# A change to a kernel

A Trainium2 kernel in raw Bass. Each change is traced through the code before it is run; then its result is given, and at the end why.

## The inputs

From the reference program:

~~~python
kernel_name = 'mk_xattn_ffn_d1_seqx_r8_a23d23'
~~~

The reference program's inputs, by name, type and shape:

~~~text
x: float32 [32, 64, 128]
ctx_1024: float32 [32, 64, 128]
fside_BxSx3_0: float32 [32, 64, 3]
L0_xattn_Wq: float32 [128, 128]
L0_xattn_bq: float32 [128]
L0_xattn_Wk: float32 [128, 128]
L0_xattn_bk: float32 [128]
L0_xattn_Wv: float32 [128, 128]
L0_xattn_bv: float32 [128]
L0_xattn_Wo: float32 [128, 128]
L0_xattn_bo: float32 [128]
L0_xattn_dist_emb: float32 [33, 16]
L0_ffn_gate_wi: float32 [128, 512]
L0_ffn_gate_bi: float32 [512]
L0_ffn_gate_wo: float32 [512, 128]
L0_ffn_gate_bo: float32 [128]
L0_ffn_exp_wi: float32 [8, 128, 512]
L0_ffn_exp_bi: float32 [8, 512]
L0_ffn_exp_wo: float32 [8, 512, 128]
L0_ffn_exp_bo: float32 [8, 128]
~~~

## The kernel

This version passes the check below. Parts that the changes do not touch are left out, as marked.

~~~python
from contextlib import ExitStack
import numpy as np
import concourse.bass as bass
from concourse import mybir
F32 = mybir.dt.float32
BF16 = mybir.dt.bfloat16
I32 = mybir.dt.int32
U32 = mybir.dt.uint32
ALU = mybir.AluOpType
ACT = mybir.ActivationFunctionType
AX = mybir.AxisListType
P = 128
# ... lines 13 to 17 left out
CAND = 32
CAP = 128
PRODUCTS = [(0, 0), (0, 1), (0, 2), (1, 0), (1, 1), (2, 0)]
def build(nc, x, ctx_in, pos, Wq, bq, Wk, bk, Wv, bv, Wo, bo, emb, g_wi, g_bi, g_wo, g_bo, e_wi, e_bi, e_wo, e_bo, out):
    B, L, D = x.shape
# ... lines 23 to 25 left out
    T = B * L // P
    F = g_wi.shape[1]
    FC = F // P
    E = e_wi.shape[0]
    NG = 4
    TG = T // NG
# ... lines 32 to 43 left out
    NC = T * CAND // P
    XWW = 3 * D + 4 * E
# ... lines 46 to 48 left out
    with st:
# ... lines 50 to 53 left out
        def sem(name):
# ... lines 55 to 70 left out
        gbo_b = sb("gbo_b", [P, D], F32)
# ... lines 72 to 78 left out
        XW = sb("XW", [P, T, XWW], BF16)
# ... lines 80 to 126 left out
        G1 = sb("G1", [P, T, P], BF16)
        GT1 = sb("GT1", [P, T, P], BF16)
        XC = sb("XC", [P, NC, XWW], BF16)
        OC = sb("OC", [P, NC, D], F32)
        OCr = sb("OCr", [P, NC, D], F32)
        OC3 = sb("OC3", [P, 3, NC, D], BF16)
        G2 = sb("G2", [P, NC, SLOTS], BF16)
# ... lines 134 to 137 left out
        LG = sb("LG", [P, TG, D], F32)
        v8 = sb("v8", [P, T, 8], F32)
        i8 = sb("i8", [P, T, 8], U32)
        i2f = sb("i2f", [P, T, 2], F32)
        vs = sb("vs", [P, T], F32)
        w2 = sb("w2", [P, T, 2], F32)
        eq = sb("eq", [P, 2, T, E], F32)
        we = sb("we", [P, 2, T, E], F32)
        Wt = sb("Wt", [P, T, E], F32)
        Wr = sb("Wr", [P, T, E], F32)
# ... lines 148 to 151 left out
        slot = sb("slot", [P, NC, E], F32)
        GT2 = sb("GT2", [P, NC, E, P], BF16)
        XG = sb("XG", [P, SLOTS], F32)
        he = sb("he", [P, 2, FC, CAP], F32)
        hr = sb("hr", [P, 2, FC, CAP], F32)
        SE = sb("SE", [P, E, FC, CAP], F32)
        eb_exp = sb("eb_exp", [P, E, FC], F32)
        eb_lin = sb("eb_lin", [P, E, FC], F32)
        memc = sb("memc", [P, NC, E], BF16)
        wsl = sb("wsl", [P, E], F32)
        Yr = sb("Yr", [P, 2, 2, D], F32)
        Y3 = sb("Y3", [P, 3, E, D], BF16)
        pair = [st.enter_context(nc.psum_tensor(f"pair{i}", [P, 1024], F32)) for i in range(4)]
        bank = [pair[i // 2][:, 512 * (i % 2):512 * (i % 2) + 512] for i in range(8)]
        SPS = [bank[0], bank[1], bank[2], bank[3]]
        PTP = [bank[4], bank[5]]
        OPS, MPS = bank[6], bank[7]
        YB = [OPS, MPS, PTP[1], OPS]
        NY = len(YB)
        d_pos, bins_done, d_binw, oh_done, q_parts, k_parts, s_mm, pool_c = map(sem, (
            "d_pos", "bins_done", "d_binw", "oh_done", "q_parts", "k_parts", "s_mm", "pool_c"))
        pool_const, d_out, var_done, rstd_done, d_small, xn_done, xb_done = map(sem, (
            "pool_const", "d_out", "var_done", "rstd_done", "d_small", "xn_done", "xb_done"))
        var2_done, rstd2_done, d_watt, d_tab, ct_tr, k_mm, v_mm, ct_ev = map(sem, (
            "var2_done", "rstd2_done", "d_watt", "d_tab", "ct_tr", "k_mm", "v_mm", "ct_ev"))
        k_hi, v_ev, xt_tr, q_mm, xt_ev, q_hi, bcol_ready, df_done = map(sem, (
            "k_hi", "v_ev", "xt_tr", "q_mm", "xt_ev", "q_hi", "bcol_ready", "df_done"))
        f_done, sq_done, d2_clamped, sqrt_done, near_done, edge_done, ge_done, d_gate = map(sem, (
            "f_done", "sq_done", "d2_clamped", "sqrt_done", "near_done", "edge_done", "ge_done", "d_gate"))
        d_ew, ao_tr, wo_mm, aot_ev, sub_done, exp_done, pv_mm, p_tr = map(sem, (
            "d_ew", "ao_tr", "wo_mm", "aot_ev", "sub_done", "exp_done", "pv_mm", "p_tr"))
        pt_ev, n2_tr, n2_ev, consts2, h_mm, sg_done, cnt_done, xc_mm = map(sem, (
            "pt_ev", "n2_tr", "n2_ev", "consts2", "h_mm", "sg_done", "cnt_done", "xc_mm"))
        xc_ev, g1_tr, xg_mm, xg_ev, g2_tr, gt2_ev, eh_mm = map(sem, (
            "xc_ev", "g1_tr", "xg_mm", "xg_ev", "g2_tr", "gt2_ev", "eh_mm"))
        se_done, he_done, dve_c, bd_zero, wq_scaled, k_r, q_r, bd_ready = map(sem, (
            "se_done", "he_done", "dve_c", "bd_zero", "wq_scaled", "k_r", "q_r", "bd_ready"))
        x2_done, mv2_done, n2_done, ao_done, lg_mm, lg_ev, rank_mm, cnt_half = map(sem, (
            "x2_done", "mv2_done", "n2_done", "ao_done", "lg_mm", "lg_ev", "rank_mm", "cnt_half"))
        dve_outer, g1_done, slot_mm, dve_inner, g2_done, ws_mm = map(sem, (
            "dve_outer", "g1_done", "slot_mm", "dve_inner", "g2_done", "ws_mm"))
        wsl_done, hr_done, y_mm, yb_done, y3_done, sc_mm, oc3_done = map(sem, (
# ... lines 194 to 201 stand in the diff
        d_cx = [sem(f"d_cx{g}") for g in range(NG)]
        d_x = [sem(f"d_x{g}") for g in range(NG)]
        x_back = [sem(f"x_back{q}") for q in range(NC)]
        d_bb = [sem(f"d_bb{i}") for i in range(4)]
        d_part = {s: [sem(f"d_{s}part{i}") for i in range(2)] for s in "qk"}
        d_stack = {s: [sem(f"d_{s}stack{i}") for i in range(2)] for s in "qk"}
        STORES = 3
        STACKS = {"k": 2, "q": 1}
        def chain(eng, s, first=0):
            n = [0]
            def link(ins):
                n[0] += 1
                ins.then_inc(s, 1)
                eng.wait_ge(s, first + n[0])
            return link, n
# ... lines 217 to 221 left out
        tiles = lambda g: slice(TG * g, TG * (g + 1))
        block = st.enter_context(nc.Block())
        @block.sync
        def _(sp):
            sp.dma_start(posq[:, :, :], pos.rearrange("b l c -> (b l) c").rearrange("(t p) c -> p t c", p=P)).then_inc(d_pos, 16)
            for b2 in range(2):
                src = pos.rearrange("(t b) k c -> b t (k c)", b=2)[b2:b2 + 1]
                sp.dma_start(posk[b2 * L:(b2 + 1) * L].rearrange("p t k c -> p t (k c)"),
                             src.broadcast_to([L, T, L * 3])).then_inc(d_pos, 16)
            for g in range(NG):
# ... lines 232 to 236 left out
            def spread_bins(t):
# ... lines 238 to 241 left out
                sp.dma_start(BB[:, t % 4, :], bins_dram[t].rearrange("j i b m -> j (i b m)").unsqueeze(1).broadcast_to([JB, NB, IB * P])
                             ).then_inc(d_bb[t % 4], 16)
            def store_parts(s, g):
                sp.wait_ge({"q": q_parts, "k": k_parts}[s], g + 1)
                now = slice(GTOK * g, GTOK * (g + 1))
                dst, src = part_dram[s][:, :, now], parts[s][:, g % 2]
                for first, last in ((0, 3), (3, 5), (5, 6)):
                    if s == "k":
                        take = src[:, 0:last - first, :]
                    else:
                        i = PRODUCTS[first][0]
                        take = src[:, i:i + 1, :].broadcast_to([P, last - first, GTOK])
                    sp.dma_start(dst[:, first:last, :], take).then_inc(d_part[s][g % 2], 16)
            def stack_parts(s, g):
# ... lines 256 to 258 left out
                now = slice(GTOK * g, GTOK * (g + 1))
# ... lines 260 to 281 left out
            for t in range(4, T):
# ... lines 283 to 289 left out
                if t == TG + 2:
# ... lines 291 to 293 left out
                    sp.dma_start(gbo_b[:, :], row(g_bo).broadcast_to([P, D])).then_inc(d_gate, 16)
# ... lines 295 to 302 left out
            for g in range(NG):
                sp.wait_ge(x_back[g], outer)
                sp.dma_start(out_dram[:, tiles(g), :], X[:, tiles(g), :]).then_inc(d_out, 16)
            sp.wait_ge(d_out, 16 * NG)
        @block.gpsimd
        def _(pool):
# ... lines 309 to 330 left out
            nc.gpsimd.tensor_tensor(rstd[:, :], vare[:, :], half_neg[:, :], ALU.pow).then_inc(rstd_done, 1)
            pool.wait_ge(rstd_done, 1)
            link(nc.gpsimd.memset(lower[:, :], 1.0))
            link(nc.gpsimd.affine_select(out=lower[:, :], in_=lower[:, :], compare_op=ALU.is_gt, fill=0.0,
                                         base=0, pattern=[[1, P]], channel_multiplier=-1))
            link(nc.gpsimd.memset(ones_bf[:, :], 1.0))
            link(nc.gpsimd.iota(slot_iota[:, :], [[1, CAP]], base=0, channel_multiplier=0, allow_small_or_imprecise_dtypes=True))
            link(nc.gpsimd.iota(exp_iota[:, :], [[1, E]], base=0, channel_multiplier=0, allow_small_or_imprecise_dtypes=True))
            nc.gpsimd.tensor_copy(ident_bf[:, :], ident[:, :]).then_inc(pool_const, 1)
            pool.wait_ge(pool_const, 5)
            pool.wait_ge(d_bo, 16)
            pool.wait_ge(xn_done, NG)
            nc.gpsimd.tensor_tensor(X[:, :, :], X[:, :, :], bo_b[:, :].unsqueeze(1).broadcast_to([P, T, D]), ALU.add).then_inc(xb_done, 1)
            pool.wait_ge(xb_done, 1)
            for g in range(NG):
                pool.wait_ge(var2_done, g + 1)
# ... lines 347 to 352 stand in the diff
            act.dma_start(tab_last[:, :], emb[NB:NB + 1, :].broadcast_to([P, H])).then_inc(d_tab, 16)
            act.dma_start(base_f[:, 0].rearrange("p h c -> p (h c)"), emb[NB:NB + 1, :].broadcast_to([BR, H])).then_inc(d_tab, 16)
            for g in range(NG):
                act.dma_start(CX[:, tiles(g), :], cx_dram[:, tiles(g), :]).then_inc(d_cx[g], 16)
                if g == 0:
                    for i, w in ((1, Wk), (2, Wv)):
                        act.dma_start(w_att[:, i, :], w).then_inc(d_watt, 16)
                    for i, v in enumerate((bq, bk, bv)):
                        act.dma_start(bcols[:, i:i + 1], col(v)).then_inc(d_small, 16)
            for i, w in ((0, Wq), (3, Wo)):
                act.dma_start(w_att[:, i, :], w).then_inc(d_watt2, 16)
            act.dma_start(bo_b[:, :], row(bo).broadcast_to([P, D])).then_inc(d_bo, 16)
            def base_values(a, c):
                nc.scalar.activation(QS[PR_ROWS:KR, a, c:c + 2, :], base_m[:, c:c + 2].unsqueeze(2).broadcast_to([BR, 2, GTOK]),
                                     ACT.Copy).then_inc(base_rows, 1)
            def evac_ct(g):
# ... lines 369 to 372 left out
                nc.scalar.activation(CT[:, g % 2, :].rearrange("p (b i j) -> p b i j", b=BG, j=JB),
                                     PTP[g % 2][:, :].rearrange("p (b j i) -> p b i j", b=BG, j=JB), ACT.Copy).then_inc(ct_ev, 1)
            def k_first(g):
# ... lines 376 to 378 left out
                nc.scalar.activation(parts["k"][:, g % 2, 0, :], bank[g][:, :], ACT.Identity, bias=bcols[:, 1:2]).then_inc(k_hi, 1)
            def values(g):
                act.wait_ge(v_mm, g + 1)
                for h2 in range(2):
                    q = slice(h2 * L, (h2 + 1) * L)
                    nc.scalar.activation(VD[q, BG * g:BG * (g + 1), :, h2 * HD:(h2 + 1) * HD],
                                         (OPS, MPS)[g % 2][q, :].rearrange("p (b c d) -> p b c d", b=BG, c=HP), ACT.Copy).then_inc(v_ev, 1)
# ... lines 386 to 398 left out
            def evac_xt(g):
# ... lines 400 to 402 left out
                nc.scalar.activation(XT[:, g % 2, :], PTP[g % 2][:, :], ACT.Copy).then_inc(xt_ev, 1)
            def q_first(g):
# ... lines 405 to 407 left out
                nc.scalar.activation(parts["q"][:, g % 2, 0, :], bank[g][:, :], ACT.Identity, bias=bcols[:, 3:4]).then_inc(q_hi, 1)
# ... lines 409 to 443 left out
            def aot(t):
# ... lines 445 to 447 left out
                nc.scalar.activation(AOT[:, t % 2, :], MPS[:, 0:P], ACT.Identity, bias=bcols[:, 2:3]).then_inc(aot_ev, 1)
            def first_part(g):
                act.wait_ge(n2_done, g + 1)
                nc.scalar.activation(XW[:, tiles(g), 0:D], XN2[:, tiles(g), :], ACT.Copy).then_inc(p0_done, 1)
            def second_part(g):
                act.wait_ge(x2r_done, g + 1)
                nc.scalar.activation(XW[:, tiles(g), D:2 * D], x2r[:, :, :], ACT.Copy).then_inc(p1_done, 1)
            def evac_n2(g):
# ... lines 456 to 458 left out
                nc.scalar.activation(XN2T[:, GTOK * g:GTOK * (g + 1)], PTP[g % 2][:, :], ACT.Copy).then_inc(n2_ev, 1)
            for t in range(T):
# ... lines 461 to 464 left out
                for half in range(2):
                    act.wait_ge(p_tr, 2 * t + half + 1)
                    nc.scalar.activation(PT[:, t % 2, 4 * half:4 * half + 4, :].rearrange("p c n -> p (c n)"),
                                         PTP[half][:, :], ACT.Copy).then_inc(pt_ev, 1)
# ... lines 469 to 481 left out
            for g in range(NG):
                for c in range(FC):
# ... lines 484 to 487 left out
                    nc.scalar.activation(GE[:, n % 2, :], SPS[n % 4][:, :], ACT.Exp, bias=gb_exp[:, c:c + 1])
                    nc.scalar.activation(GR[:, n % 2, :], SPS[n % 4][:, :], ACT.Relu, bias=gbi[:, c:c + 1]).then_inc(ge_done, 1)
                    if g == 0 and c == 1:
                        aot(T - 1)
                    if c == FC - 2 and g < NG - 1:
                        evac_n2(g + 1)
                if 1 <= g < NG - 1:
# ... lines 495 to 499 left out
            for i in range(2):
                nc.scalar.activation(w_eo[:, 4 * i:4 * i + 4], w_eo[:, 4 * i:4 * i + 4], ACT.Copy, scale=SELU_SCALE).then_inc(eo_scaled, 1)
            for i in range(2):
                act.wait_ge(eb_mm, i + 1)
                nc.scalar.activation(ebo_rows[0:1, 4 * i:4 * i + 4, :].rearrange("a e h -> a (e h)"), SPS[2 + i][0:1, :], ACT.Copy).then_inc(eb_row, 1)
# ... lines 505 to 508 left out
            with act.Fori(0, outer) as ro:
                for q in range(NC):
                    act.wait_ge(xc_mm, ro * NC + q + 1)
                    nc.scalar.activation(XC[:, q, :], bank[q][:, 0:XWW], ACT.Copy).then_inc(xc_ev, 1)
                for half in range(2):
                    act.wait_ge(g1_tr, ro * 2 + half + 1)
                    nc.scalar.activation(GT1[:, half * (T // 2):(half + 1) * (T // 2), :].rearrange("p t n -> p (t n)"),
                                         PTP[half][:, :].bitcast(BF16), ACT.Copy).then_inc(gt1_ev, 1)
                with act.Fori(ro * inner, ro * inner + inner) as k:
                    for i in range(2):
                        act.wait_ge(xg_mm, k * 2 + i + 1)
                        nc.scalar.activation(XG[:, i * 512:(i + 1) * 512], (OPS, MPS)[i][:, :], ACT.Copy).then_inc(xg_ev, 1)
                    def weigh(i):
# ... lines 522 to 527 left out
                        last.then_inc(y0_done, 1)
                    for e in range(E):
# ... lines 530 to 532 left out
                        h = bank[e % 4]
# ... lines 534 to 542 left out
        def _(dve):
# ... lines 544 to 547 left out
            nc.vector.tensor_tensor(df, posq[:, :, :].unsqueeze(2).broadcast_to([P, T, L, 3]), posk, ALU.subtract).then_inc(df_done, 1)
            for g in range(NG):
# ... lines 550 to 552 left out
                if g == 1:
                    dve.wait_ge(d_small, 48)
                    nc.vector.tensor_scalar(bcols[:, 3:4], bcols[:, 0:1], SC, None, ALU.mult).then_inc(bcol_ready, 1)
# ... lines 556 to 559 left out
            nc.vector.tensor_scalar(vare[:, :], mv[:, :, 1], EPS, None, ALU.add).then_inc(var_done, 1)
            dve.wait_ge(d_watt2, 32)
            nc.vector.tensor_scalar(w_q[:, :], w_att[:, 0, :], SC, None, ALU.mult).then_inc(wq_scaled, 1)
            dve.wait_ge(sq_done, 1)
            link(nc.vector.tensor_tensor(d2, df[:, :, :, 0], df[:, :, :, 1], ALU.add))
            link(nc.vector.tensor_tensor(d2, d2, df[:, :, :, 2], ALU.add))
            nc.vector.tensor_scalar(d2, d2, 1e-30, 1e30, ALU.max, ALU.min).then_inc(d2_clamped, 1)
            def split(s, g, first_step=False):
# ... lines 568 to 570 left out
                nc.vector.scalar_tensor_tensor(out=rest[:, :], in0=bank[g][:, :], scalar=bias, in1=p3[:, 0, :],
                                               op0=ALU.add, op1=ALU.subtract).then_inc(done_r, 1)
# ... lines 573 to 575 left out
            def split_end(s, g):
# ... lines 577 to 580 left out
                nc.vector.tensor_tensor(p3[:, 2, :], rest[:, :], p3[:, 1, :], ALU.subtract).then_inc(done, 1)
                dve.wait_ge(done, g + 1)
            def shifts(ts):
                return nc.vector.scalar_tensor_tensor(out=shift[:, ts], in0=mv[:, ts, 0], scalar=-1.0, in1=rstd[:, ts], op0=ALU.mult, op1=ALU.mult)
            dve.wait_ge(rstd_done, 1)
            shifts(slice(0, T)).then_inc(shift_done, 1)
# ... lines 587 to 589 left out
            link(nc.vector.tensor_scalar(dv, dv, NB / MAX_DIST, float(NB), ALU.mult, ALU.min))
            nc.vector.tensor_scalar(rt, dv, 2.0 ** 23, -2.0 ** 23, ALU.add, ALU.add).then_inc(near_done, 1)
            dve.wait_ge(d_tab, 48)
            link(nc.vector.tensor_tensor(tab[:, :], tab[:, :], tab_last[:, :], ALU.subtract))
            link(nc.vector.tensor_copy(tab_h[:, 0], tab[:, :]))
            link(nc.vector.tensor_tensor(tab_r[:, :], tab[:, :], tab_h[:, 0], ALU.subtract))
            link(nc.vector.tensor_copy(tab_h[:, 1], tab_r[:, :]))
            link(nc.vector.tensor_tensor(tab_h[:, 2], tab_r[:, :], tab_h[:, 1], ALU.subtract))
            dve.wait_ge(bd_zero, 1)
            for j in range(JB):
                q = slice(NB * j, NB * (j + 1))
# ... lines 601 to 603 left out
            nc.vector.tensor_tensor(binv[:, :, :], rt, dv, ALU.subtract).then_inc(bins_done, 1)
# ... lines 605 to 608 left out
            link(nc.vector.tensor_tensor(base_f[:, 1, 1, :], odd_even[:, :, 1], odd_even[:, :, 0], ALU.subtract))
            for s in range(3):
                link(nc.vector.tensor_copy(base_s[:, s], base_f[:, 1]))
                if s < 2:
                    link(nc.vector.tensor_tensor(base_f[:, 1], base_f[:, 1], base_s[:, s], ALU.subtract))
            dve.wait_ge(pool_const, 1)
            link(nc.vector.memset(base_m[:, :], 0.0))
            for r in range(BR):
                last = nc.vector.scalar_tensor_tensor(out=base_m[:, :], in0=base_s[:, r % 3, r // 3], scalar=ident[PR_ROWS:KR, PR_ROWS + r:PR_ROWS + r + 1],
                                                      in1=base_m[:, :], op0=ALU.mult, op1=ALU.add)
# ... lines 619 to 629 left out
            def parts2(g):
                dve.wait_ge(p0_done, g + 1)
                nc.vector.tensor_tensor(x2r[:, :, :], XN2[:, tiles(g), :], XW[:, tiles(g), 0:D], ALU.subtract).then_inc(x2r_done, 1)
            def parts2_end(g):
                dve.wait_ge(x2r_done, g + 1)
                dve.wait_ge(p1_done, g + 1)
                nc.vector.tensor_tensor(XW[:, tiles(g), 2 * D:3 * D], x2r[:, :, :], XW[:, tiles(g), D:2 * D], ALU.subtract).then_inc(p2_done, 1)
                dve.wait_ge(p2_done, g + 1)
            def after_attention(r, t):
                if r is not None:
                    dve.wait_ge(wo_mm, r + 1)
                    nc.vector.tensor_tensor(X[:, r, :], X[:, r, :], MPS[:, P:2 * P], ALU.add).then_inc(x2_done, 1)
                if t is not None:
                    dve.wait_ge(pv_mm, t + 1)
                    o = OPS[:, 0:HP * VW].rearrange("p (c w) -> p c w", w=VW)
                    nc.vector.reciprocal(rsum[:, :].rearrange("p (c h) -> p c h", h=2), o[:, :, 2 * HD:VW]).then_inc(rsum_done, 1)
# ... lines 646 to 648 left out
                if t is not None:
# ... lines 650 to 652 left out
                    nc.vector.tensor_tensor(AO[:, t % 2, :].rearrange("p (c h d) -> p c h d", c=HP, h=2),
                                            o[:, :, 0:2 * HD].rearrange("p c (h d) -> p c h d", h=2),
                                            rsum[:, :].rearrange("p (c h) -> p c h", h=2).unsqueeze(3).broadcast_to([P, HP, 2, HD]),
                                            ALU.mult).then_inc(ao_done, 1)
                if r is not None:
                    dve.wait_ge(stats_done, r + 1)
                    nc.vector.bn_aggr(mv[:, r, :], stats[:, r, :]).then_inc(mv2_done, 1)
                    if r % TG == TG - 1:
                        dve.wait_ge(mv2_done, r + 1)
                        g = r // TG
                        nc.vector.tensor_scalar(vare[:, tiles(g)], mv[:, tiles(g), 1], EPS, None, ALU.add).then_inc(var2_done, 1)
# ... lines 664 to 671 left out
            for t in range(T):
# ... lines 673 to 679 left out
                nc.vector.tensor_tensor(PR[:, t % 2].rearrange("p h (i k) -> p h i k", i=2), rows,
                                        mx[:, t % 2].unsqueeze(2).unsqueeze(3).broadcast_to([P, H, 2, L // 2]), ALU.subtract).then_inc(sub_done, 1)
                if t + 2 < T:
                    one_hot(t + 2)
                if t >= 1:
                    after_attention(t - 2 if t >= 2 else None, t - 1)
                if t == 0:
                    split_end("q", NG - 1)
                if t >= 6 and t % TG == 2:
                    shifts2(t // TG - 1)
                if 7 <= t < T - 1 and t % TG == 3:
                    parts2(t // TG - 1)
                if t >= 8 and t % TG == 0:
                    parts2_end(t // TG - 2)
                if t == 9:
                    dve.wait_ge(d_gate, 64)
                    nc.vector.tensor_scalar(w_go[:, :, :], w_go[:, :, :], SELU_SCALE, None, ALU.mult)
                    nc.vector.tensor_scalar(gb_exp[:, :], gbi[:, :], float(np.log(SELU_ALPHA)), None, ALU.add).then_inc(consts2, 1)
# ... lines 698 to 714 stand in the diff
                link(nc.vector.tensor_copy(i2f[:, ts, :], i8[:, ts, 0:2]))
                for k_ in range(2):
                    last = nc.vector.tensor_tensor(eq[:, k_, ts], i2f[:, ts, k_:k_ + 1].broadcast_to([P, T, E]), e_(exp_iota), ALU.is_equal)
                link(last)
# ... lines 719 to 729 stand in the diff
                    dve.wait_ge(ge_done, n + 1)
                    if c == 0 and g >= 2:
                        dve.wait_ge(lg_mm, g - 1)
                    nc.vector.scalar_tensor_tensor(out=SG[:, g % 2, c, :], in0=GE[:, n % 2, :], scalar=SELU_ALPHA,
# ... lines 734 to 739 stand in the diff
                    dve.wait_ge(gb_ready, 1)
                    shifts2(NG - 1)
                    parts2(NG - 2)
                    dve.wait_ge(d_ew, 16 * (2 * E + 2))
                    nc.vector.tensor_scalar(eb_lin[:, :, :], ebi[:, :, :], -SELU_ALPHA, None, ALU.add)
# ... lines 745 to 757 stand in the diff
            link(nc.vector.tensor_scalar(rank[:, :], Ub[:, :], -FAR, FAR, ALU.mult, ALU.add))
            dve.wait_ge(rank_mm, 1)
            link(nc.vector.tensor_tensor(rank[:, :], rank[:, :], MPS[:, T * E:T * E + T], ALU.add))
            nc.vector.reduce_max(cnt[:, 0:1], MPS[:, T * E + T:T * E + 2 * T], AX.X)
            link(nc.vector.reduce_sum(cnt[:, 2:], MPS[:, 0:T * E].rearrange("p (t e) -> p e t", e=E), AX.X))
            link(nc.vector.reduce_max(cnt[:, 1:2], cnt[:, 2:], AX.X))
            nc.vector.tensor_scalar(cnt[:, 0:1], cnt[:, 0:1], float(CAND - 1), float(CAND), ALU.add, ALU.max)
            link(nc.vector.tensor_scalar(cnt[:, 1:2], cnt[:, 1:2], float(CAP - 1), float(CAP), ALU.add, ALU.max))
            link(nc.vector.tensor_scalar(cnt[:, 1:2], cnt[:, 1:2], float(MAXRI * CAP), None, ALU.min))
# ... lines 767 to 778 stand in the diff
            inner = dve.value_load(cnt_i[0:1, 1:2], min_val=1, max_val=MAXRI)
            OSTEPS, ISTEPS = 10, 2
            dve.wait_ge(g1_zero, 1)
            with dve.Fori(0, outer) as ro:
                olink, on = chain(dve, dve_outer, ro * OSTEPS)
                for j in range(TG):
                    last = nc.vector.tensor_tensor(G1[:, j::TG, j * CAND:(j + 1) * CAND],
                                                   rank[:, j::TG].unsqueeze(2).broadcast_to([P, NC, CAND]),
                                                   slot_iota[:, 0:CAND].unsqueeze(1).broadcast_to([P, NC, CAND]), ALU.is_equal)
                last.then_inc(g1_done, 1)
                dve.wait_ge(g1_done, ro + 1)
                olink(nc.vector.tensor_scalar(rank[:, :], rank[:, :], -float(CAND), None, ALU.add))
                olink(nc.vector.memset(OC[:, :, :], 0.0))
                dve.wait_ge(mem_mm, ro + 1)
                nc.vector.tensor_copy(memc[:, :, :], OPS[:, 0:NC * E].rearrange("p (q e) -> p q e", e=E)).then_inc(mem_ev, 1)
                dve.wait_ge(mem_ev, ro + 1)
                olink(nc.vector.tensor_scalar(slot[:, :, :], memc[:, :, :], -FAR, FAR, ALU.mult, ALU.add))
                dve.wait_ge(slot_mm, ro + 1)
                olink(nc.vector.tensor_tensor(slot[:, :, :], slot[:, :, :], MPS[:, 0:NC * E].rearrange("p (q e) -> p q e", e=E), ALU.add))
                with dve.Fori(ro * inner, ro * inner + inner) as k:
                    ilink, inn = chain(dve, dve_inner, k * ISTEPS)
                    for q in range(NC):
                        last = nc.vector.tensor_tensor(G2[:, q, :].rearrange("p (e s) -> p e s", e=E),
                                                       slot[:, q, :].unsqueeze(2).broadcast_to([P, E, CAP]),
                                                       slot_iota[:, :].unsqueeze(1).broadcast_to([P, E, CAP]), ALU.is_equal)
                        last.then_inc(g2_done, 1)
                    dve.wait_ge(g2_done, k * NC + NC)
                    ilink(nc.vector.tensor_scalar(slot[:, :, :], slot[:, :, :], -float(CAP), None, ALU.add))
                    def evac_gt2(q):
                        dve.wait_ge(g2_tr, k * NC + q + 1)
                        nc.vector.tensor_copy(GT2[:, q].rearrange("p e n -> p (e n)"), PTP[q % 2][:, :].bitcast(BF16)).then_inc(gt2_ev, 1)
                    def selu(e):
                        dve.wait_ge(he_done, k * E + e + 1)
                        for c in range(FC // 2, FC):
                            last = nc.vector.tensor_scalar(hr[:, e % 2, c, :], bank[e % 4][:, c * CAP:(c + 1) * CAP],
                                                           eb_lin[:, e, c:c + 1], -SELU_ALPHA, ALU.add, ALU.max)
                        last.then_inc(hr_done, 1)
                        dve.wait_ge(hr_done, k * E + e + 1)
                        nc.vector.scalar_tensor_tensor(out=SE[:, e], in0=he[:, e % 2], scalar=SELU_ALPHA, in1=hr[:, e % 2],
                                                       op0=ALU.min, op1=ALU.add).then_inc(se_done, 1)
                    def weigh_rest(i):
                        dve.wait_ge(y0_done, k * NY + i + 1)
                        for j in range(2):
                            e = 2 * i + j
                            last = nc.vector.scalar_tensor_tensor(out=Yr[:, i % 2, j], in0=YB[i][:, j * D:(j + 1) * D], scalar=wsl[:, e:e + 1],
                                                                  in1=Y3[:, 0, e, :], op0=ALU.mult, op1=ALU.subtract)
                        last.then_inc(yr_done, 1)
                        dve.wait_ge(yr_done, k * NY + i + 1)
                        es = slice(2 * i, 2 * i + 2)
                        nc.vector.tensor_copy(Y3[:, 1, es], Yr[:, i % 2]).then_inc(yb_done, 1)
                        dve.wait_ge(yb_done, k * NY + i + 1)
                        nc.vector.tensor_tensor(Y3[:, 2, es], Yr[:, i % 2], Y3[:, 1, es], ALU.subtract).then_inc(y3_done, 1)
# ... lines 831 to 833 left out
                    nc.vector.reduce_sum(wsl[:, :], OPS[:, 0:3 * E].rearrange("p (e s) -> p e s", s=3), AX.X).then_inc(wsl_done, 1)
# ... lines 835 to 844 left out
                    ilink(nc.vector.tensor_tensor(OC[:, :, :], OC[:, :, :], bank[4][:, :].rearrange("p (q h) -> p q h", q=NC), ALU.add))
                    assert inn[0] == ISTEPS, inn
                for i in range(2):
                    qs = slice(2 * i, 2 * i + 2)
                    olink(nc.vector.tensor_copy(OC3[:, 0, qs], OC[:, qs, :]))
                    olink(nc.vector.tensor_tensor(OCr[:, qs, :], OC[:, qs, :], OC3[:, 0, qs], ALU.subtract))
                    olink(nc.vector.tensor_copy(OC3[:, 1, qs], OCr[:, qs, :]))
                    nc.vector.tensor_tensor(OC3[:, 2, qs], OCr[:, qs, :], OC3[:, 1, qs], ALU.subtract).then_inc(oc3_done, 1)
                for q in range(NC):
                    dve.wait_ge(back_mm, ro * NC + q + 1)
                    nc.vector.tensor_tensor(X[:, tiles(q), :], X[:, tiles(q), :], bank[q][:, :].rearrange("p (t h) -> p t h", t=TG), ALU.add).then_inc(x_back[q], 1)
                for q in range(NC):
# ... lines 857 to 859 left out
        def _(pe):
            mm, tr = nc.tensor.matmul, nc.tensor.transpose
            def ctx_transposes(g):
# ... lines 863 to 865 left out
                for u in range(TG):
                    last = tr(PTP[g % 2][:, u * P:(u + 1) * P], CX[:, TG * g + u, :], ident[:, :])
                last.then_inc(ct_tr, 1)
            def project_kv(g):
                pe.wait_ge(ct_ev, g + 1)
                mm(bank[g][:, :], w_att[:, 1, :], CT[:, g % 2, :], start=True, stop=True).then_inc(k_mm, 1)
# ... lines 872 to 874 left out
                for b in range(BG):
                    for h2 in range(2):
                        last = mm((OPS, MPS)[g % 2][h2 * L:(h2 + 1) * L, b * L:(b + 1) * L],
# ... lines 878 to 883 left out
            for g in range(NG):
                project_kv(g)
                if g + 2 < NG:
                    ctx_transposes(g + 2)
            def x_transposes(g):
# ... lines 889 to 891 left out
                else:
                    pe.wait_ge(ct_ev, NG)
                for u in range(TG):
                    last = tr(PTP[g % 2][:, u * P:(u + 1) * P], XN[:, g % 2, u, :], ident[:, :])
                last.then_inc(xt_tr, 1)
            def project_q(g):
                pe.wait_ge(xt_ev, g + 1)
                pe.wait_ge(k_r, g + 1)
                mm(bank[g][:, :], w_q[:, :], XT[:, g % 2, :], start=True, stop=True).then_inc(q_mm, 1)
# ... lines 901 to 904 left out
            def biases(t):
# ... lines 906 to 913 left out
                for i in range(IB):
                    ih, i8_ = i // 8, i % 8
                    o = SPS[two + ih][:, :].rearrange("p (h i j) -> p i h j", h=H, i=8)[:, i8_]
                    for s in range(3):
                        mm(o, OH[:, t % 2, i * P:(i + 1) * P], BD[:, s], start=(i8_ == 0 and s == 0), stop=False, skip_group_check=True)
            def scores(t):
# ... lines 920 to 925 left out
                for b2 in range(2):
                    q0 = (t % TG) * P + b2 * L
                    for c in range(HP):
                        for ih in range(2):
                            last = mm(SPS[two + ih][b2 * L:(b2 + 1) * L, c * L:(c + 1) * L],
# ... lines 931 to 934 left out
            def p_transposes(t):
                pe.wait_ge(exp_done, t + 1)
                for half in range(2):
                    if t >= 1:
                        pe.wait_ge(pt_ev, 2 * (t - 1) + half + 1)
                    else:
                        pe.wait_ge(xt_ev, NG)
                    for c in range(4):
                        cc = 4 * half + c
                        last = tr(PTP[half][:, c * P:(c + 1) * P], PR[:, t % 2, 2 * cc:2 * cc + 2, :].rearrange("p h k -> p (h k)"), ident[:, :])
                    last.then_inc(p_tr, 1)
            def p_v(t):
                if t >= 1:
                    pe.wait_ge(ao_done, t)
                else:
                    pe.wait_ge(v_ev, 2 * NG)
                for c in range(HP):
                    if c % 4 == 0:
                        pe.wait_ge(pt_ev, 2 * t + c // 4 + 1)
                    for b2 in range(2):
                        last = mm(OPS[b2 * L:(b2 + 1) * L, c * VW:(c + 1) * VW], PT[:, t % 2, c, b2 * L:(b2 + 1) * L],
                                  VD[:, 2 * t + b2, c, :], start=True, stop=True)
                last.then_inc(pv_mm, 1)
            def ao_transpose(t):
# ... lines 959 to 961 left out
                tr(MPS[:, 0:P], AO[:, t % 2, :], ident[:, :]).then_inc(ao_tr, 1)
            def out_project(t):
                pe.wait_ge(aot_ev, t + 1)
                mm(MPS[:, P:2 * P], AOT[:, t % 2, :], w_att[:, 3, :], start=True, stop=True).then_inc(wo_mm, 1)
# ... lines 966 to 973 left out
            def n2_transposes(g):
# ... lines 975 to 979 left out
                for u in range(TG):
                    last = tr(PTP[g % 2][:, u * P:(u + 1) * P], XN2[:, TG * g + u, :], ident[:, :])
                last.then_inc(n2_tr, 1)
            def hidden(g, c):
# ... lines 984 to 992 left out
                mm(SPS[n % 4][:, :], w_gi[:, c * P:(c + 1) * P], XN2T[:, GTOK * g:GTOK * (g + 1)], start=True, stop=True).then_inc(h_mm, 1)
# ... lines 994 to 1008 left out
                    out_project(t - 1)
                if t + 2 < T:
                    scores(t + 2)
            def gate_correction():
                for c in range(FC):
                    last = mm(OPS[:, 0:D], neg_alpha[:, :], w_go[:, c, :], start=(c == 0), stop=(c == FC - 1))
                last.then_inc(gb_mm, 1)
            def expert_corrections():
                for i in range(2):
                    pe.wait_ge(eo_scaled, i + 1)
                    for c in range(FC // 2):
                        last = mm(SPS[2 + i][0:1, :], neg_alpha[:, 0:1], w_eo[:, 4 * i:4 * i + 4, c, :], start=(c == 0), stop=(c == FC // 2 - 1))
                    last.then_inc(eb_mm, 1)
            def logits(g):
                pe.wait_ge(sg_done, FC * (g + 1))
                if g >= 2:
# ... lines 1025 to 1037 stand in the diff
            n2_transposes(1)
            out_project(T - 1)
            pe.wait_ge(consts2, 1)
            gate_correction()
            for g in range(1, NG):
                for c in range(FC):
                    hidden(g, c)
                if g < NG - 1:
                    n2_transposes(g + 1)
# ... lines 1047 to 1057 stand in the diff
            inner = pe.value_load(cnt_i[0:1, 1:2], min_val=1, max_val=MAXRI)
            pe.wait_ge(eb_row, 2)
            with pe.Fori(0, outer) as ro:
                pe.wait_ge(g1_done, ro + 1)
                for q in range(NC):
                    for j in range(TG):
                        last = mm(OPS[:, q * E:(q + 1) * E], G1[:, TG * q + j, :], XW[:, TG * q + j, 3 * D + 3 * E:], start=(j == 0), stop=(j == TG - 1))
                last.then_inc(mem_mm, 1)
                def places():
                    pe.wait_ge(mem_ev, ro + 1)
                    for q in range(NC - 1):
                        mm(MPS[:, (q + 1) * E:NC * E].rearrange("p (q e) -> p q e", e=E), ones_bf[:, :],
# ... lines 1070 to 1086 stand in the diff
                        pe.wait_ge(xc_ev, ro * NC + q + 1)
                        for s in range(3):
                            for i in range(2):
                                last = mm((OPS, MPS)[i][:, :], XC[:, q, s * D:(s + 1) * D], G2[:, q, i * 512:(i + 1) * 512],
                                          start=(q == 0 and s == 0), stop=(q == NC - 1 and s == 2))
                                if q == NC - 1 and s == 2:
                                    last.then_inc(xg_mm, 1)
                    def g2_transposes(q):
                        if q >= 2:
                            pe.wait_ge(gt2_ev, k * NC + q - 1)
                        pb = PTP[q % 2][:, :].bitcast(BF16)
                        for e in range(E):
                            last = tr(pb[:, e * P:(e + 1) * P], G2[:, q, e * CAP:(e + 1) * CAP], ident_bf[:, :])
                        last.then_inc(g2_tr, 1)
                    def hidden(e):
                        if e >= 4:
                            pe.wait_ge(se_done, k * E + e - 3)
                        b = bank[e % 4]
                        for c in range(FC):
                            last = mm(b[:, c * CAP:(c + 1) * CAP], w_ei[:, e, c * P:(c + 1) * P], XG[:, e * CAP:(e + 1) * CAP],
                                      start=True, stop=True)
                        last.then_inc(eh_mm, 1)
                    def output(e):
# ... lines 1110 to 1113 left out
                        if e == 4:
                            pe.wait_ge(gt2_ev, k * NC + NC)
                        if e == E - 2:
                            pe.wait_ge(yr_done, k * NY + 1)
                        o = YB[i][:, j * D:(j + 1) * D]
                        mm(o, ones_row[:, :], ebo_rows[:, e, :], start=True, stop=False)
                        for c in range(FC):
                            last = mm(o, SE[:, e, c, :], w_eo[:, e, c, :], start=False, stop=(c == FC - 1))
                        if j == 1:
                            last.then_inc(y_mm, 1)
                    def scatter(i):
                        pe.wait_ge(y3_done, k * NY + i + 1)
                        for q in range(NC):
                            for e in range(2 * i, 2 * i + 2):
                                for s in range(3):
                                    last = mm(PTP[0][:, q * D:(q + 1) * D], GT2[:, q, e, :], Y3[:, s, e, :],
                                              start=(i == 0 and q == 0 and e == 0 and s == 0), stop=(e == E - 1 and s == 2), skip_group_check=True)
                        return last
                    pe.wait_ge(gt1_ev, ro * 2 + 2)
# ... lines 1133 to 1136 left out
                    for e in range(E):
                        for q in range(NC):
                            last = mm(OPS[:, 3 * e:3 * e + 3], G2[:, q, e * CAP:(e + 1) * CAP],
                                      XC[:, q, 3 * D + e:3 * D + 3 * E:E], start=(q == 0), stop=(q == NC - 1))
# ... lines 1141 to 1153 left out
                for q in range(NC):
                    if q % 2 == 0:
                        pe.wait_ge(oc3_done, ro * 2 + q // 2 + 1)
                    for j in range(TG):
                        for s in range(3):
                            last = mm(bank[q][:, j * D:(j + 1) * D], GT1[:, TG * q + j, :], OC3[:, s, q, :], start=(s == 0), stop=(s == 2))
# ... lines 1160 to 1178 left out
~~~

## The check

Each version is built for the chip and then run in the instruction-level simulator with its race detector on. The run must end, and the outputs must be finite and agree with the reference within bounds. A version can fail by a data race, a semaphore race, a deadlock, NaN or inf, wrong values, a read of memory that it has not written, or a refusal by the build. The simulator fills memory that was never written with NaN and refuses most reads of bytes that still belong to an earlier tile. The race detector takes semaphore waits and drains, with what follows from them, as order. Queue order serves between TensorE's matmuls and transposes, except in the row-tile case below; on another engine it does not order a compute instruction's write after an earlier compute instruction's read, whatever the distance. It also counts as data races, when nothing orders them, two engines on one PSUM bank and 32-partition quadrant, reads included; two matmuls from different row tiles of one tiling mode into one bank and quadrant; and two Pool instructions in which different Q7 cores both read or both write the same 16 partitions, the cores being counted from each operand's start partition. A wait on an engine's compute instruction covers its earlier compute instructions. Most reads of SBUF or PSUM bytes last written under another tensor's name are refused, padding included.

## Change 1, to the kernel above

~~~diff
--- before.py
+++ after.py
@@ -194,8 +194,8 @@
             "wsl_done", "hr_done", "y_mm", "yb_done", "y3_done", "sc_mm", "oc3_done"))
         shift_done, p0_done, p1_done, p2_done, x2r_done, eb_mm, eb_row = map(sem, (
             "shift_done", "p0_done", "p1_done", "p2_done", "x2r_done", "eb_mm", "eb_row"))
-        mem_mm, mem_ev, y0_done, yr_done, gt1_ev, eo_scaled, g1_zero = map(sem, (
-            "mem_mm", "mem_ev", "y0_done", "yr_done", "gt1_ev", "eo_scaled", "g1_zero"))
+        mem_mm, mem_ev, y0_done, yr_done, gt1_ev, eo_scaled, g1_zero, vs_done, w3_done = map(sem, (
+            "mem_mm", "mem_ev", "y0_done", "yr_done", "gt1_ev", "eo_scaled", "g1_zero", "vs_done", "w3_done"))
         gb_mm, gb_ready, back_mm, d_watt2, d_bo, base_ready, base_rows = map(sem, (
             "gb_mm", "gb_ready", "back_mm", "d_watt2", "d_bo", "base_ready", "base_rows"))
         rsum_done, stats_done, vd_zero = map(sem, ("rsum_done", "stats_done", "vd_zero"))
@@ -347,6 +347,18 @@
                 nc.gpsimd.tensor_tensor(rstd[:, tiles(g)], vare[:, tiles(g)], half_neg[:, tiles(g)], ALU.pow).then_inc(rstd2_done, 1)
             pool.wait_ge(mv2_done, T)
             nc.gpsimd.memset(G1[:, :, :].rearrange("p t n -> p (t n)").bitcast(F32), 0.0).then_inc(g1_zero, 1)
+            pool.wait_ge(f_done, 1)
+            pool.wait_ge(vs_done, 1)
+            link(nc.gpsimd.tensor_tensor(w2[:, :, :], v8[:, :, 0:2], vs[:, :].unsqueeze(2).broadcast_to([P, T, 2]), ALU.mult))
+            for k_ in range(2):
+                last = nc.gpsimd.tensor_tensor(we[:, k_], eq[:, k_], w2[:, :, k_:k_ + 1].broadcast_to([P, T, E]), ALU.mult)
+            link(last)
+            link(nc.gpsimd.tensor_tensor(Wt[:, :, :], we[:, 0], we[:, 1], ALU.add))
+            w3 = [XW[:, :, 3 * D + s * E:3 * D + (s + 1) * E] for s in range(3)]
+            link(nc.gpsimd.tensor_copy(w3[0], Wt[:, :, :]))
+            link(nc.gpsimd.tensor_tensor(Wr[:, :, :], Wt[:, :, :], w3[0], ALU.subtract))
+            link(nc.gpsimd.tensor_copy(w3[1], Wr[:, :, :]))
+            nc.gpsimd.tensor_tensor(w3[2], Wr[:, :, :], w3[1], ALU.subtract).then_inc(w3_done, 1)
         @block.scalar
         def _(act):
             act.dma_start(tab[:, :], emb[0:NB, :].unsqueeze(0).broadcast_to([JB, NB, H])).then_inc(d_tab, 16)
@@ -698,17 +710,20 @@
             after_attention(None, T - 1)
             after_attention(T - 2, None)
             dve.wait_ge(pool_const, 5)
-            def top2(g):
-                dve.wait_ge(lg_mm, g + 1)
-                nc.vector.tensor_tensor(LG[:, :, :], (OPS, MPS)[g % 2][:, :].rearrange("p (t h) -> p t h", t=TG),
-                                        gbo_b[:, :].unsqueeze(1).broadcast_to([P, TG, D]), ALU.add).then_inc(lg_ev, 1)
-                dve.wait_ge(lg_ev, g + 1)
-                for u in range(TG):
+            def gate_logits(g, us, n):
+                dve.wait_ge(lg_mm, n)
+                nc.vector.tensor_tensor(LG[:, us, :], (OPS, MPS)[g % 2][:, :].rearrange("p (t h) -> p t h", t=TG)[:, us, :],
+                                        gbo_b[:, :].unsqueeze(1).broadcast_to([P, us.stop - us.start, D]), ALU.add).then_inc(lg_ev, 1)
+                dve.wait_ge(lg_ev, n)
+            def maxima(g, us):
+                for u in range(us.start, us.stop):
                     last = nc.vector.max(v8[:, TG * g + u, :], LG[:, u, :])
                 link(last)
-                for u in range(TG):
+            def places_of_maxima(g, us):
+                for u in range(us.start, us.stop):
                     last = nc.vector.max_index(i8[:, TG * g + u, :], v8[:, TG * g + u, :], LG[:, u, :])
-                link(last)
+                return last
+            every = slice(0, TG)
             def choose():
                 ts = slice(0, T)
                 e_ = lambda a: a[:, :].unsqueeze(1).broadcast_to([P, T, E])
@@ -719,11 +734,7 @@
                 link(nc.vector.tensor_tensor(XW[:, ts, 3 * D + 3 * E:], eq[:, 0, ts], eq[:, 1, ts], ALU.add))
                 nc.vector.reduce_max(Ub[:, ts], XW[:, ts, 3 * D + 3 * E:], AX.X).then_inc(f_done, 1)
                 link(nc.vector.tensor_tensor(vs[:, ts], v8[:, ts, 0], v8[:, ts, 1], ALU.add))
-                link(nc.vector.reciprocal(vs[:, ts], vs[:, ts]))
-                link(nc.vector.tensor_tensor(w2[:, ts, :], v8[:, ts, 0:2], vs[:, ts].unsqueeze(2).broadcast_to([P, T, 2]), ALU.mult))
-                for k_ in range(2):
-                    last = nc.vector.tensor_tensor(we[:, k_, ts], eq[:, k_, ts], w2[:, ts, k_:k_ + 1].broadcast_to([P, T, E]), ALU.mult)
-                link(last)
+                nc.vector.reciprocal(vs[:, ts], vs[:, ts]).then_inc(vs_done, 1)
             for g in range(NG):
                 for c in range(FC):
                     n = FC * g + c
@@ -734,6 +745,12 @@
                                                    in1=GR[:, n % 2, :], op0=ALU.min, op1=ALU.add).then_inc(sg_done, 1)
                     if n == 1:
                         after_attention(T - 1, None)
+                    if g == 2 and c == 0:
+                        parts2(NG - 1)
+                    if g == 3 and c == 0:
+                        link(places_of_maxima(1, every))
+                    if g == 3 and c == 1:
+                        parts2_end(NG - 1)
                 if g == 0:
                     dve.wait_ge(gb_mm, 1)
                     nc.vector.tensor_tensor(gbo_b[:, :], gbo_b[:, :], OPS[:, 0:D], ALU.add).then_inc(gb_ready, 1)
@@ -745,13 +762,18 @@
                     nc.vector.tensor_scalar(eb_exp[:, :, :], ebi[:, :, :], float(np.log(SELU_ALPHA)), None, ALU.add).then_inc(consts2, 1)
                     dve.wait_ge(consts2, 2)
                 if g >= 1:
-                    top2(g - 1)
+                    gate_logits(g - 1, every, g)
+                    maxima(g - 1, every)
+                    if g != 2:
+                        link(places_of_maxima(g - 1, every))
                 if g == 1:
                     parts2_end(NG - 2)
-                    parts2(NG - 1)
-                if g == 2:
-                    parts2_end(NG - 1)
-            top2(NG - 1)
+            for u in range(TG):
+                one = slice(u, u + 1)
+                gate_logits(NG - 1, one, NG + u)
+                maxima(NG - 1, one)
+                last = places_of_maxima(NG - 1, one)
+            link(last)
             choose()
             ts = slice(0, T)
             FAR = 4.0 * B * L
@@ -767,12 +789,6 @@
             link(nc.vector.tensor_copy(cnt_i[:, :], cnt[:, 0:2]))
             nc.vector.tensor_scalar(cnt_i[:, 0:1], cnt_i[:, 0:1], CAND.bit_length() - 1, None, ALU.logical_shift_right).then_inc(cnt_half, 1)
             nc.vector.tensor_scalar(cnt_i[:, 1:2], cnt_i[:, 1:2], CAP.bit_length() - 1, None, ALU.logical_shift_right).then_inc(cnt_done, 1)
-            link(nc.vector.tensor_tensor(Wt[:, ts, :], we[:, 0, ts], we[:, 1, ts], ALU.add))
-            w3 = [XW[:, ts, 3 * D + s * E:3 * D + (s + 1) * E] for s in range(3)]
-            link(nc.vector.tensor_copy(w3[0], Wt[:, ts, :]))
-            link(nc.vector.tensor_tensor(Wr[:, ts, :], Wt[:, ts, :], w3[0], ALU.subtract))
-            link(nc.vector.tensor_copy(w3[1], Wr[:, ts, :]))
-            link(nc.vector.tensor_tensor(w3[2], Wr[:, ts, :], w3[1], ALU.subtract))
             dve.wait_ge(cnt_half, 1)
             dve.wait_ge(cnt_done, 1)
             outer = dve.value_load(cnt_i[0:1, 0:1], min_val=1, max_val=P // CAND)
@@ -1025,13 +1041,15 @@
                     pe.wait_ge(lg_ev, g - 1)
                 else:
                     pe.wait_ge(x2_done, T)
+                last_group = g == NG - 1
                 o = (OPS, MPS)[g % 2]
                 if g == 0:
                     pe.wait_ge(gb_ready, 1)
                 for u in range(TG):
                     for c in range(FC):
                         last = mm(o[:, u * D:(u + 1) * D], SG[:, g % 2, c, u * P:(u + 1) * P], w_go[:, c, :], start=(c == 0), stop=(c == FC - 1))
-                last.then_inc(lg_mm, 1)
+                    if last_group or u == TG - 1:
+                        last.then_inc(lg_mm, 1)
             hidden(0, 2)
             ao_transpose(T - 1)
             hidden(0, 3)
@@ -1047,11 +1065,11 @@
                 logits(g - 1)
             pe.wait_ge(pool_const, 5)
             logits(NG - 1)
-            expert_corrections()
             pe.wait_ge(f_done, 1)
             mm(MPS[:, 0:T * E].rearrange("p (t e) -> p t e", e=E), ones_bf[:, :], XW[:, :, 3 * D + 3 * E:], start=True, stop=True)
             mm(MPS[:, T * E:T * E + T], lower[:, :], Ub[:, :], start=True, stop=True)
             mm(MPS[:, T * E + T:T * E + 2 * T], ones_bf[:, :], Ub[:, :], start=True, stop=True).then_inc(rank_mm, 1)
+            expert_corrections()
             pe.wait_ge(cnt_done, 1)
             pe.wait_ge(d_ew, 16 * (2 * E + 2))
             outer = pe.value_load(cnt_i[0:1, 0:1], min_val=1, max_val=P // CAND)
@@ -1070,17 +1088,19 @@
                            memc[:, q:q + 1, :].broadcast_to([P, NC - 1 - q, E]), start=(q == 0), stop=False, skip_group_check=True)
                     mm(MPS[:, 0:NC * E].rearrange("p (q e) -> p q e", e=E), lower[:, :], memc[:, :, :], start=False, stop=True,
                        skip_group_check=True).then_inc(slot_mm, 1)
-                for q in range(NC):
-                    if q == 1:
-                        places()
-                    for j in range(TG):
-                        last = mm(bank[q][:, 0:XWW], G1[:, TG * q + j, :], XW[:, TG * q + j, :], start=(j == 0), stop=(j == TG - 1))
-                    last.then_inc(xc_mm, 1)
-                for half in range(2):
+                def g1_transposes(half):
                     pb = PTP[half][:, :].bitcast(BF16)
                     for u in range(T // 2):
                         last = tr(pb[:, u * P:(u + 1) * P], G1[:, half * (T // 2) + u, :], ident_bf[:, :])
                     last.then_inc(g1_tr, 1)
+                g1_transposes(0)
+                places()
+                pe.wait_ge(w3_done, 1)
+                for q in range(NC):
+                    for j in range(TG):
+                        last = mm(bank[q][:, 0:XWW], G1[:, TG * q + j, :], XW[:, TG * q + j, :], start=(j == 0), stop=(j == TG - 1))
+                    last.then_inc(xc_mm, 1)
+                g1_transposes(1)
                 with pe.Fori(ro * inner, ro * inner + inner) as k:
                     for q in range(NC):
                         pe.wait_ge(g2_done, k * NC + q + 1)
~~~

### Trace

1. The diff, hunk by hunk.
- Hunk 1: adds semaphores `vs_done` and `w3_done`.
- Hunk 2: Pool takes over `w2`, `we`, `Wt`, `Wr` and the three weight column blocks of `XW`, behind `f_done` and `vs_done`, and increments `w3_done`.
- Hunk 3: `top2` is split into `gate_logits(g, us, n)`, `maxima` and `places_of_maxima`; touches `LG`, `OPS`/`MPS`, `lg_mm`, `lg_ev`, `v8`, `i8`.
- Hunk 4: `choose` ends with the reciprocal on `vs_done`; the `w2`/`we` lines leave VectorE.
- Hunk 5: `parts2(3)`, `places_of_maxima(1)` and `parts2_end(3)` move into the `c` loop.
- Hunk 6: groups 0 to 2 are handled whole; group 3 is handled one tile `u` at a time with `n = NG + u`.
- Hunk 7: the `Wt`/`w3` block leaves VectorE with its links.
- Hunk 8: `logits(3)` increments `lg_mm` after each `u`.
- Hunk 9: `expert_corrections()` moves after the `rank_mm` matmuls.
- Hunk 10: in the outer loop, `g1_transposes(0)`, `places()`, a wait on `w3_done`, the `xc` matmuls, then `g1_transposes(1)`.

2. Shapes. `bank[q][:, :].rearrange("p (t h) -> p t h", t=TG)` is added to `X[:, tiles(q), :]`, so TG·D = 512. The transposes `PTP[..][:, u * P:(u + 1) * P]` for `u` in `range(TG)` with `XN2[:, TG * g + u, :]` fit TG = 4, D = 128, T = 16. A bank is `512` fp32 columns; `MPS = bank[7]`.

3. Counts on `lg_mm` and `lg_ev`. TensorE: `if last_group or u == TG - 1`. Groups 0, 1, 2 give `lg_mm` = 1, 2, 3; group 3 gives 4, 5, 6, 7 for u = 0..3. VectorE: `gate_logits(g - 1, every, g)` waits for 1, 2, 3; `gate_logits(NG - 1, one, NG + u)` waits for 4, 5, 6, 7. `lg_ev` rises by one per call and is waited at the same `n`. TensorE's `pe.wait_ge(lg_ev, g - 1)` asks for 1 (g = 2) and 2 (g = 3); the SG guard `dve.wait_ge(lg_mm, g - 1)` asks for 1 and 2. Every value is reached, so these counts give no hang.

4. Group 3 in PSUM. `o = (OPS, MPS)[g % 2]` is `MPS` for g = 3. TensorE writes `o[:, u * D:(u + 1) * D]`: columns 0–127 for u = 0, 128–255 for u = 1, 256–383, 384–511, all in bank 7 and on all 128 partitions.
VectorE for u = 0 waits `lg_mm >= 4`, then reads `MPS[...][:, 0:1, :]`, columns 0–127, all 128 partitions.
Question: is anything ordering that read against the u = 1 matmuls? Inside `for u in range(TG)` of `logits` there is no wait. The waits before the loop are `sg_done >= FC * 4` and `lg_ev >= 2`. The wait `lg_mm >= 4` covers the u = 0 matmuls and earlier ones only. So the FC matmuls for u = 1 into columns 128–255 run unordered with VectorE's read of columns 0–127. The same holds for u = 1 against u = 2 (wait 5) and u = 2 against u = 3 (wait 6). Only u = 3 (wait 7) reads after all writes.
The Trainium skill, PSUM — Partial Sum Buffer, states that two engines on one bank and quadrant collide even at disjoint columns. The check counts this as a data race. All four quadrants of bank 7 are shared here, and no wait on any schedule separates the pair.

5. Accumulation bits in the same loop. Each `u` starts with `start=(c == 0)`, which clears the bits of the bank after the previous `u` has finished its group; data of earlier columns stays. That loop order is as before and gives right sums.

6. `LG` reuse across the deferred `places_of_maxima(1, every)`. After the g = 2 loop, `gate_logits(1, ...)` writes `LG`, `maxima(1)` links. At g = 3, c = 0, `link(places_of_maxima(1, every))` reads `LG` and waits for itself. The next write of `LG` is `gate_logits(2, every, 3)` after the g = 3 loop, behind that link. Closed by the link.
In the last loop, the first write `LG[:, 0:1]` follows `link(places_of_maxima(2, every))`. Write of `LG[:, u]` for u ≥ 1 touches a slice that the unlinked `max_index` of u − 1 does not read. `maxima` links before `max_index` reads `v8`. `link(last)` after the loop precedes `choose`'s read of `i8`. No hazard here.

7. `parts2(3)` at g = 2, c = 0 writes `x2r`; the last reader `parts2_end(2)` ran at g = 1 and waited `p2_done >= 3`, with `p1_done >= 3` covering ScalarE's read. It waits `p0_done >= 4`; `parts2_end(3)` waits `p1_done >= 4`. Where ScalarE calls `first_part(3)` and `second_part(3)` is left out (lines 495–499), so a cycle through `ge_done` cannot be tested. Both calls move later on VectorE.

8. Pool's block. `pool.wait_ge(f_done, 1)` covers the `eq` writes, since `reduce_max` follows them on VectorE. `pool.wait_ge(vs_done, 1)` covers `vs` and `v8`. All operands are SBUF; the ops are mult, add, subtract and copy, starting at partition 0, so each Q7 core keeps its own 16 partitions. The two `we` writes go to different `k_` halves and the link follows the second. Each later step but the last, which increments `w3_done`, is linked. Pool writes `XW` columns 3D to 3D+3E; TensorE's `rank_mm` and `mem_mm` matmuls read `3 * D + 3 * E:`, disjoint bytes. The definition of Pool's `link` is left out; its five `pool_const` increments match `pool.wait_ge(pool_const, 5)`, and further links would carry that count on.

9. Waits that left with hunk 7. The `xc` matmuls read all of `XW[:, t, :]`, formerly ordered through `cnt_done`/`g1_done`. Now `pe.wait_ge(w3_done, 1)` stands before them, and `w3_done` has one increment. Covered.

10. `expert_corrections()` after `rank_mm`. It writes `SPS[2 + i][0:1, :]`, banks 2 and 3, while VectorE reads `MPS`, bank 7. `pe.wait_ge(eb_row, 2)` precedes the loop whose `xc` matmuls reuse banks 2 and 3. Different banks, and the reuse is guarded.

11. Outer loop reorder. `g1_transposes(0)` writes bank 4 after `g1_done >= ro + 1`. For ro ≥ 1 that increment follows VectorE's read of `bank[4]` in the `OC` add, which is linked. ScalarE's `GT1` copy of the earlier trip is behind `pe.wait_ge(gt1_ev, ro * 2 + 2)`. `g1_tr` still counts half 0 then half 1. `places()` waits `mem_ev`, which VectorE gives after `mem_mm`, already issued. ScalarE waits `xc_mm` before `g1_tr`, and both arrive. No cycle appears.

12. Weighing. The one fault shown by printed lines is step 4: VectorE reads bank 7 after `lg_mm >= 4` while TensorE writes the next 128 columns of the same bank and quadrants with no order between them. It is present on every schedule and is met before the routing loop. A hang through the moved `parts2` calls rests on lines left out and is not supported by what is printed. The forecast is a PSUM bank conflict, reported as a data race.

Verdict before the run: it fails with a data race (chance of passing: 4 in 100).

### Result

The version failed with a data race.

~~~text
PsumBankConflict: PSUM bank conflict (core 0): DVE READ(pair3) and the earlier PE WRITE(pair3) both use PSUM bank 7, partitions 0-31, and nothing orders them: the earlier instruction is PE instruction #1900 and engine DVE is only synchronized with PE instructions through #1888.
Prior Instruction I-3874 :  PE Matmult out=[dt.float32@pair3_set+896:[[1024, 128], [1, 128]]] in=[dt.float32@w_go_set+384:[[512, 128], [1, 128]], dt.float32@SG_set+3968:[[4096, 128], [1, 128]]] start_tensor_calc=False stop_tensor_calc=True tile_size=(128, 128) tile_position=(0, 0)  update:S[lg_mm]++1
Current Instruction I-1422 : DVE TensorTensor wait:S[lg_mm]>=4 out=[dt.float32@LG_set:[[512, 128], [1, 128]]] in=[dt.float32@pair3_set+512:[[1024, 128], [1, 128]], dt.float32@gbo_b_set:[[128, 128], [1, 128]]] op=AluOpType.add  update:S[lg_ev]++1
~~~

## Trying a fix

Step 4 found it. The message pairs the `u` = 0 read at `pair3_set+512` (`lg_mm>=4`, synchronized through PE #1888) with the `u` = 3 matmul at `+896`, PE #1900. Tiles of group 3 need separate banks; `SPS[0:4]` are free after `sg_done >= FC * 4`.

~~~diff
--- before.py
+++ after.py
@@ -713,5 +713,6 @@
             def gate_logits(g, us, n):
                 dve.wait_ge(lg_mm, n)
-                nc.vector.tensor_tensor(LG[:, us, :], (OPS, MPS)[g % 2][:, :].rearrange("p (t h) -> p t h", t=TG)[:, us, :],
+                o = SPS[us.start] if g == NG - 1 else (OPS, MPS)[g % 2]
+                nc.vector.tensor_tensor(LG[:, us, :], o[:, :].rearrange("p (t h) -> p t h", t=TG)[:, us, :],
                                         gbo_b[:, :].unsqueeze(1).broadcast_to([P, us.stop - us.start, D]), ALU.add).then_inc(lg_ev, 1)
                 dve.wait_ge(lg_ev, n)
@@ -1047,4 +1048,6 @@
                     pe.wait_ge(gb_ready, 1)
                 for u in range(TG):
+                    if last_group:
+                        o = SPS[u]
                     for c in range(FC):
                         last = mm(o[:, u * D:(u + 1) * D], SG[:, g % 2, c, u * P:(u + 1) * P], w_go[:, c, :], start=(c == 0), stop=(c == FC - 1))
~~~

Each read of group 3 now has a bank that later tiles leave alone. The `sg_done` wait implies ScalarE's last `SPS` reads through `ge_done`, and `f_done` puts `expert_corrections()` and `rank_mm` after VectorE's reads. Counts and tensor space stay unchanged. The remaining risk is a fault hidden behind this one, in Pool's moved work or the reordered routing loop, whose definitions are partly left out; it looks modest. Chance of passing: 86 in 100.

The patched version passed the check.

The run confirms that one bank per tile of group 3 removes the conflict and that no second fault lay behind it in the simulator; the patched version was not run on a chip. The patch cures the fault: `logits` and `gate_logits` both take `SPS[u]`, with no wait added. It gives up no part of the change, and the increment per tile stays. Separate banks are not the only cure, as "need" in the try suggests: a wait of TensorE on `lg_ev` before each next tile's matmuls would also order the pair. The Pool block and the reordered loop passed too, but no run tested either alone.

## Why change 1 failed

The rule stands in the message and in the Trainium skill, PSUM — Partial Sum Buffer: two engines on one bank × quadrant collide even at disjoint columns. Before the change the single `lg_mm` increment of group 3 followed the whole `u` loop, so the read came after every write.

A chip would be harmed too: by that page, overlap raises `PSUM_COLLISION` and the reader mostly gets wrong data (not run on a chip).

The trace in hindsight. Step 4 decided it, with the right cause. It argued from the u = 1 matmuls; the message names the last matmul of u = 3, equally uncovered by the wait.

Step 9 is false in "formerly ordered through `cnt_done`/`g1_done`": the removed `w3` lines stood after the `cnt_done` increment, so of the two only `g1_done` covered them.

Step 8's "five `pool_const` increments match" is a guess about a left-out `link`: if `link` counted on `pool_const`, the five printed links plus the explicit increment would give six.

Step 7 left open a cycle that rests on left-out ScalarE lines. The patched version keeps the moved `parts2` calls and the Pool block, and it ran to the end without a hang or a race in the simulator.

To carry over. When a semaphore increment moves from the end of a matmul group into its loop so that a reader can start early, check which PSUM bank and quadrant the remaining matmuls write. Disjoint columns of one bank do not separate two engines; each early-read piece needs its own bank or quadrant, or the later matmuls there must wait for the read.
